# A change to a kernel

A Trainium2 kernel in raw Bass. Each change is traced through the code before it is run; then its result is given, and at the end why.

## The inputs

From the reference program:

~~~python
kernel_name = 'mk_xattn_ffn_d2_seqx_r4_0e161b'
~~~

The reference program's inputs, by name, type and shape:

~~~text
x: float32 [16, 128, 256]
ctx_1024: float32 [16, 128, 256]
mask_Bx1x1xS2_ik0: int32 [16, 1, 1, 128]
L0_xattn_Wq: float32 [256, 256]
L0_xattn_bq: float32 [256]
L0_xattn_Wk: float32 [256, 256]
L0_xattn_bk: float32 [256]
L0_xattn_Wv: float32 [256, 256]
L0_xattn_bv: float32 [256]
L0_xattn_gamma: float32 [256]
L0_xattn_beta: float32 [256]
L0_ffn_Wr: float32 [8, 256]
L0_ffn_br: float32 [8]
L0_ffn_Wl1: float32 [8, 256, 1024]
L0_ffn_bl1: float32 [8, 1024]
L0_ffn_Wl2: float32 [8, 512, 256]
L0_ffn_bl2: float32 [8, 256]
L0_ffn_biases_N: float32 [8]
L1_xattn_Wq: float32 [256, 1024]
L1_xattn_Wk: float32 [256, 1024]
L1_xattn_Wv: float32 [256, 1024]
L1_xattn_Wk_ip: float32 [256, 1024]
L1_xattn_Wv_ip: float32 [256, 1024]
L1_xattn_Wk_ap: float32 [256, 1024]
L1_xattn_Wv_ap: float32 [256, 1024]
L1_xattn_Wo: float32 [1024, 256]
L1_xattn_bo: float32 [256]
L1_xattn_rel_k: float32 [33, 64]
L1_xattn_rel_v: float32 [33, 64]
L1_xattn_alpha: float32 []
L1_xattn_beta: float32 []
L1_ffn_w1: float32 [1024, 256]
L1_ffn_conv_w: float32 [1024, 1, 3]
L1_ffn_conv_b: float32 [1024]
L1_ffn_w2: float32 [256, 1024]
~~~

## The kernel

This version passes the check below. Parts that the changes do not touch are left out, as marked.

~~~python
from contextlib import ExitStack
import itertools
import numpy as np
import concourse.bass as bass
from concourse import mybir
F32 = mybir.dt.float32
BF16 = mybir.dt.bfloat16
I32 = mybir.dt.int32
U32 = mybir.dt.uint32
ALU = mybir.AluOpType
ACT = mybir.ActivationFunctionType
X = mybir.AxisListType.X
P = 128
NB = 16
D = 256
# ... lines 16 to 28 left out
BANDW = P + 2 * MAXREL
NE = 8
# ... lines 31 to 33 left out
ROWS_E = NB * P + P
N_TILES = (NB * P * TOPK + NE * (P - 1)) // P
class Link:
    def __init__(self, eng, sem, per):
        self.eng, self.sem, self.per, self.n, self.base = eng, sem, per, 0, 0
# ... lines 39 to 45 left out
    def wait(self, count):
        apart(self.eng, self.sem, count)
# ... lines 48 to 51 left out
def since(eng, sem, count):
    if isinstance(count, int) and count <= 0:
        return
    eng.wait_ge(sem, count)
def apart(eng, sem, count):
    if not isinstance(count, int):
        count = eng.to_reg(count)
        eng.wait_ge(sem, 1)
    since(eng, sem, count)
def constants():
# ... lines 62 to 66 left out
    row = np.arange(P)
    c["side"] = np.stack([row % STRIP // DH0 == u for u in range(2)], axis=1).astype(np.float32)
    parts = np.zeros((P, 1), np.float32)
# ... lines 70 to 74 left out
    c["list"] = np.tile(e * ROWS_E, (P, 1))
# ... lines 76 to 89 left out
def layer0(nc, t, shared):
    with ExitStack() as ctx:
        early, used = shared["early"], [0]
        def sb(name, shape, dt=F32):
            n = int(np.prod(shape[1:]))
            if dt != F32 or used[0] + n > early.shape[1]:
                return ctx.enter_context(nc.sbuf_tensor(name, shape, dt))
            a = early[:, used[0]:used[0] + n]
            used[0] += n
            if len(shape) == 3:
                a = a.rearrange("p (a b) -> p a b", a=shape[1])
            if len(shape) == 4:
                a = a.rearrange("p (a b c) -> p a b c", a=shape[1], b=shape[2])
            return a
        def ps(name, shape, dt=F32):
            return ctx.enter_context(nc.psum_tensor(name, shape, dt))
        def sem(name):
            shared["semaphores"].append(nc.alloc_semaphore(name=name))
            return shared["semaphores"][-1]
# ... lines 109 to 112 left out
        ident, before, ones = cst("ident"), cst("before"), cst("ones")
# ... lines 114 to 126 left out
        zeros = sb("a_zeros", [P, D])
# ... lines 128 to 163 left out
        count = sb("a_count", [P, NE])
        count_i = sb("a_count_i", [P, NE], I32)
# ... lines 166 to 175 left out
        tr = sb("a_tr", [P, N_TILES])
        text_w = ctx.enter_context(nc.sbuf_tensor("a_text_w", [P, KD, INNER], F32))
        text_c = ctx.enter_context(nc.sbuf_tensor("a_text_c", [P, KD, EARLY_TILES * P], F32))
        text_v = [ctx.enter_context(nc.sbuf_tensor(f"a_text_v{k}", [P, 512], F32)) for k in range(TEXT_BANKS)]
        S = [ps(f"a_S{j}", [P, MT0, P]) for j in range(HPT)]
        M = [ps(f"a_M{j}", [P, 512]) for j in range(2)]
        T = [ps(f"a_T{j}", [P, 512]) for j in range(2)]
# ... lines 183 to 187 left out
        s_in = [sem(f"a_in{p}") for p in range(2)]
        s_mask = [sem(f"a_mask_in{p}") for p in range(2)]
        s_ctx = [sem(f"a_ctx{p}") for p in range(2)]
        s_res = [sem(f"a_res{p}") for p in range(2)]
        s_x1out = [sem(f"a_x1out{p}") for p in range(2)]
        names = ("keep var rstd xn t_mm t_sb q_mm q_sb k_mm k_sb v_mm v_sb s_mm s_max s_exp p_mm p_sb pv_mm ot_sb ot_mm att var1 rstd1 "
# ... lines 194 to 200 stand in the diff
        l_norm, l_out, l_choose, l_fin = (sem("al_" + n) for n in "norm out choose final".split())
        l_norm2 = sem("al_norm2")
        l_pool = [sem(f"al_pool{k}") for k in range(3)]
# ... lines 204 to 217 left out
        def by_batch(steps):
            def run(eng):
                for b in range(6):
                    steps(b, b // 2, b % 2)
                with eng.Fori(3, NB // 2 - 2) as i:
# ... lines 223 to 227 left out
        def there(b):
            return not isinstance(b, int) or 0 <= b < NB
        def rows_of(d, b):
            return d[bass.ds(b, 1)].rearrange("o p d -> (o p) d")
# ... lines 232 to 244 stand in the diff
        def text_store(eng, n, copied, count):
            k, dst, rows, _ = text_part(n)
            eng.wait_ge(copied, count)
            eng.dma_start(dst, rows).then_inc(shared["s_text_out"][k], 16)
        @block.sync
        def _(sp):
# ... lines 251 to 253 left out
            def load(b, p):
                since(sp, g["xn"], b - 1)
                sp.dma_start(x_in[p][:, :], rows_of(t["x"], b)).then_inc(s_in[p], 16)
            def load_mask(b, p):
                since(sp, g["keep"], b - 1)
                sp.dma_start(mask_in[p][:, :], t["mask"][bass.ds(b, 1)].rearrange("o s -> (o s)").partition_broadcast(P))\
# ... lines 260 to 263 left out
            def load_residual(b, p):
                since(sp, g["x1"], b - 1)
                sp.dma_start(x_res[p][:, :], rows_of(t["x"], b)).then_inc(s_res[p], 16)
                sp.dma_start(c_res[p][:, :], rows_of(t["ctx"], b)).then_inc(s_res[p], 16)
            load(0, 0)
            load_context(0, 0)
            load(1, 1)
# ... lines 271 to 275 left out
            load(2, 0)
            load(3, 1)
            load_mask(2, 0)
            load_mask(3, 1)
            def steps(b, i, p):
                if there(b + 2):
                    load_context(b + 2, p)
                if there(b + 4):
                    load(b + 4, p)
# ... lines 285 to 291 left out
                    load_mask(b + 4, p)
                if isinstance(b, int) and b == NB - 4:
                    sp.dma_start(text_w[:, :, :], t["L1_Wv0"].rearrange("(k p) n -> p k n", p=P)).then_inc(s_text, 16)
# ... lines 295 to 306 stand in the diff
        def _(pool):
            nc.gpsimd.memset(zeros[:, :], 0.0).then_inc(s_setup, 1)
            nc.gpsimd.memset(shared["mhalf"][:, :], -0.5).then_inc(s_setup, 1)
# ... lines 310 to 325 left out
                inverse_std(links[n], eps, g[var], g[done], b, n)
            def residual(b, i, p):
                pool.wait_ge(s_res[p], 32 * (i + 1))
# ... lines 329 to 334 stand in the diff
                                                 xn1[p][:, :], None).then_inc(s_sc[p], 16)
            def listing(b, p):
                nc.gpsimd.tensor_copy(shared["slots"][:, bass.ds(b, 1), :].rearrange("p o k -> p (o k)"), slot_i[p][:, :])
                nc.gpsimd.tensor_copy(shared["best_at"][:, bass.ds(b, 1), :].rearrange("p o k -> p (o k)"), best_at[p][:, 0:TOPK])
                apart(pool, g["listed"], b + 1)
                nc.gpsimd.tensor_tensor(listed[:, :, :], listed[:, :, :], hot[p][:, :, :], ALU.add).then_inc(g["listed"], 1)
            def masks(b, i, p):
                pool.wait_ge(s_mask[p], 16 * (i + 1))
                if not isinstance(b, int) or b > 1:
# ... lines 344 to 371 left out
            for p in range(2):
                pool.wait_ge(s_sc[p], 32 * (NB // 2))
        @block.scalar
        def _(act):
# ... lines 376 to 409 left out
            def attended(b):
                act.wait_ge(g["pv_mm"], b + 1)
                since(act, g["ot_mm"], b)
                nc.scalar.activation(oT[:, :, :], T[0][:, :].rearrange("p (m n) -> p m n", m=MT0), ACT.Copy).then_inc(g["ot_sb"], 1)
            def next_rows(b):
                act.wait_ge(g["t1_mm"], b + 1)
                since(act, g["r_mm"], b)
                nc.scalar.activation(xn1T[:, :, :], T[1][:, 0:D].rearrange("p (c n) -> p c n", c=KD), ACT.Copy).then_inc(g["t1_sb"], 1)
# ... lines 418 to 420 left out
            def text_values(halves):
                for n in halves:
                    k, _, rows, bank = text_part(n)
                    act.wait_ge(text_mm, n + 1)
                    since(act, shared["s_text_out"][k], 16 * (n // TEXT_BANKS))
                    nc.scalar.activation(rows, bank, ACT.Copy).then_inc(text_sb, 1)
                    text_store(act, n, text_sb, n + 1 if n < TEXT_BANKS else n - 1)
# ... lines 428 to 431 left out
            def steps(b, i, p):
# ... lines 433 to 450 left out
                if there(b + 2):
                    project(b + 2, p)
# ... lines 453 to 462 stand in the diff
            def transposes(b, p):
                pe.wait_ge(g["xn"], b + 1)
# ... lines 465 to 479 left out
            def keys(b, i, p):
# ... lines 481 to 483 left out
                if isinstance(b, int) and b == 0:
                    pe.wait_ge(s_wk, 32)
                strips(M[1], wk, [cT[p][:, c, :] for c in range(KD)], range(KD), g["k_mm"])
            def values(b, p):
                if isinstance(b, int) and b == 0:
# ... lines 489 to 493 left out
            def scores(b, p):
# ... lines 495 to 497 left out
                for j, r in enumerate(strip):
                    nc.tensor.matmul(S[j][:, :, :], ones_b[r, :], masked[p][r, :].unsqueeze(1).to_broadcast([STRIP, MT0, P]),
# ... lines 500 to 517 left out
            def attend(b, p):
# ... lines 519 to 521 left out
                for m in range(MT0):
                    for k in range(HPT):
                        strip, side = 2 * (m % 2) + k // 2, 2 * (m // 2) + k % 2
                        ins = nc.tensor.matmul(T[0][k * STRIP:(k + 1) * STRIP, m * P:(m + 1) * P], va[p][:, m * HPT + k, :],
                                               pT[strip][:, side, :], start=True, stop=True, tile_position=(0, k * STRIP))
                ins.then_inc(g["pv_mm"], 1)
            def attention(b):
                pe.wait_ge(g["ot_sb"], b + 1)
                for m in range(MT0):
                    ins = nc.tensor.transpose(T[0][:, m * P:(m + 1) * P], oT[:, m, :], ident)
                ins.then_inc(g["ot_mm"], 1)
            def next_rows(b, p):
                pe.wait_ge(g["xn1"], b + 1)
                since(pe, g["picked"], b)
                for c in range(KD):
                    ins = nc.tensor.transpose(T[1][:, c * P:(c + 1) * P], xn1[p][:, c * P:(c + 1) * P], ident)
                ins.then_inc(g["t1_mm"], 1)
            def router(b):
                if isinstance(b, int) and b == 0:
                    pe.wait_ge(s_later, LATER_READY)
                pe.wait_ge(g["t1_sb"], b + 1)
                for c in range(KD):
                    ins = nc.tensor.matmul(T[1][:, D:D + NE], xn1T[:, c, :], wr[:, c, :], start=(c == 0), stop=(c == KD - 1))
                ins.then_inc(g["r_mm"], 1)
            def places(b, p):
                if isinstance(b, int) and b == 0:
                    pe.wait_ge(s_setup, 6)
                pe.wait_ge(g["listed"], b + 1)
                pe.wait_ge(g["hot"], b + 1)
                dst = T[1][:, D + NE:D + 2 * NE]
                for k in range(TOPK):
# ... lines 553 to 559 stand in the diff
                    for k in range(TOPK):
                        ins = nc.tensor.matmul(dst, ones_b[:, :], hot[p][:, k, :], start=False, stop=(k == TOPK - 1))
                ins.then_inc(g["pos_mm"], 1)
            def text_values(halves):
                for n in halves:
                    k, at, w = n % TEXT_BANKS, n // 2 * P, n % 2 * 512
# ... lines 566 to 568 left out
                    since(pe, text_sb, n + 1 - TEXT_BANKS)
# ... lines 570 to 579 left out
            def steps(b, i, p):
                if there(b - 2):
                    attention(b - 2)
                if there(b - 4):
                    places(b - 4, p)
# ... lines 585 to 600 left out
                if there(b - 1):
                    attend(b - 1, 1 - p)
                if there(b + 1):
# ... lines 604 to 613 stand in the diff
        def _(dve):
            dve.wait_ge(s_const, 16)
            norm, out, pick = (Link(dve, s, n) for s, n in ((l_norm, 1), (l_out, 4), (l_choose, 3)))
            fin = Link(dve, l_fin, 17)
            fin.begin(0)
            def norm_stats(b, i, p):
                dve.wait_ge(s_in[p], 16 * (i + 1))
# ... lines 621 to 633 left out
            def keys(b, p):
# ... lines 635 to 637 left out
                for c in range(KD):
                    ins = nc.vector.scalar_tensor_tensor(kT[:, c, :, :], M[1][:, c * P:(c + 1) * P].unsqueeze(1).to_broadcast([P, 2, P]),
# ... lines 640 to 648 left out
            o = T[0][:, :].rearrange("p (h d) -> p h d", h=NH)
# ... lines 650 to 653 left out
            def attention_out(done):
                out.wait(done)
                nc.vector.tensor_tensor(att[:, :, :], o[:, :, 0:DH0], den[:, :].unsqueeze(2).to_broadcast([P, NH, DH0]), ALU.mult)\
                    .then_inc(g["att"], 1)
            def out_rows(b, p):
                if isinstance(b, int) and b == 0:
# ... lines 660 to 682 left out
            def rows_normal(b, i, p):
                dve.wait_ge(g["rstd2"], b + 1)
                since(dve, s_sc[p], 32 * i)
                nc.vector.tensor_scalar(xn1[p][:, :], x1[p][:, :], agg[:, 2, 0:1], rstd[:, 2, 1:2], ALU.subtract, ALU.mult)\
                    .then_inc(g["xn1"], 1)
            def choose_score(b):
                pick.begin(b)
                if isinstance(b, int) and b == 0:
                    fin(nc.vector.tensor_tensor(biases[:, :], br[:, :], pick_bias[:, :], ALU.add))
                dve.wait_ge(g["r_mm"], b + 1)
                nc.vector.tensor_tensor(escore[:, bass.ds(b, 1), :].rearrange("p o e -> p (o e)"), T[1][:, D:D + NE], br[:, :], ALU.add)
                return pick.add(nc.vector.tensor_tensor(biased[:, :], T[1][:, D:D + NE], biases[:, :], ALU.add))
# ... lines 695 to 701 left out
            def choose_hot(b, p, done):
                since(dve, g["pos_mm"], b - 1)
                pick.wait(done)
                nc.vector.tensor_tensor(hot[p][:, :, :], cst("expert").unsqueeze(1).to_broadcast([P, TOPK, NE]),
                                        best_at[p][:, 0:TOPK].unsqueeze(2).to_broadcast([P, TOPK, NE]), ALU.is_equal).then_inc(g["hot"], 1)
            def list_rows(b, p):
                dve.wait_ge(g["pos_mm"], b + 1)
# ... lines 709 to 714 stand in the diff
                apart(dve, g["picked"], b + 1)
                with nc.allow_low_precision(reason="whole numbers below 2 ** 24"):
                    nc.vector.tensor_reduce(slot_i[p][:, :], picked_row[:, :, :], X, ALU.add).then_inc(g["slot"], 1)
# ... lines 718 to 723 left out
            def steps(b, i, p):
                front, ahead, behind, rows_ready, lists = there(b + 3), there(b + 1), there(b - 2), there(b - 3), there(b - 4)
# ... lines 726 to 731 stand in the diff
                if lists:
                    list_slots(b - 4, i - 2, p)
# ... lines 734 to 741 left out
                if behind:
                    rows = out_rows(b - 2, p)
                if there(b):
                    maxima(b, 1)
                if behind:
                    rows = out_stats(rows)
                if rows_ready:
                    best = choose_score(b - 3)
                if behind:
                    out_var(rows)
# ... lines 752 to 759 left out
                if behind:
                    rows = rows_scaled(b - 2)
                if rows_ready:
                    choose_hot(b - 3, 1 - p, best)
                if behind:
                    rows_out(b - 2, i - 1, p, rows)
                    rows_stats(b - 2, p)
            by_batch(steps)(dve)
# ... lines 768 to 774 stand in the diff
            fin(nc.vector.tensor_tensor(cmp8[:, :, :], cst("upto").rearrange("p (a b) -> p a b", a=NE),
                                        ntile[:, :].unsqueeze(1).to_broadcast([P, NE, NE]), ALU.mult))
            fin(nc.vector.tensor_reduce(tile_end[:, :], cmp8[:, :, :], X, ALU.add))
# ... lines 778 to 781 left out
            fin(nc.vector.tensor_tensor(cmpt[:, :, :], tile_end[:, :].unsqueeze(1).to_broadcast([P, N_TILES, NE]),
                                        tt[:, :].unsqueeze(2).to_broadcast([P, N_TILES, NE]), ALU.is_le))
            fin(nc.vector.tensor_reduce(te[:, :], cmpt[:, :, :], X, ALU.add))
            nc.vector.tensor_copy(shared["tile_expert"][:, :], te[:, :])
            fin(nc.vector.tensor_tensor(cmpt[:, :, :], cst("expert").unsqueeze(1).to_broadcast([P, N_TILES, NE]),
                                        te[:, :].unsqueeze(2).to_broadcast([P, N_TILES, NE]), ALU.is_equal))
# ... lines 788 to 794 stand in the diff
            fin.end()
            for n in range(EARLY_HALVES - 4, EARLY_HALVES - 2):
                k, _, rows, bank = text_part(n)
                dve.wait_ge(text_mm, n + 1)
                dve.wait_ge(shared["s_text_out"][k], 16 * (n // TEXT_BANKS))
                nc.vector.tensor_copy(rows, bank).then_inc(text_dv, 1)
def experts(nc, t, shared):
    with ExitStack() as ctx:
        def sb(name, shape, dt=F32):
            return ctx.enter_context(nc.sbuf_tensor(name, shape, dt))
        def ps(name, shape, dt=F32):
            return ctx.enter_context(nc.psum_tensor(name, shape, dt))
        def sem(name):
            shared["semaphores"].append(nc.alloc_semaphore(name=name))
            return shared["semaphores"][-1]
        a, z = CONST_AT["ident"]
# ... lines 811 to 817 stand in the diff
        bias = [sb(f"b_bias{p}", [P, 2 * KH]) for p in range(2)]
        own = [[sb(f"b_w{p}{h}", [P, KD, HE]) for h in range(2)] for p in range(2)]
        out = [sb(f"b_out{p}", [P, D]) for p in range(2)]
        zeros = sb("b_zeros", [P, BANDW])
# ... lines 822 to 828 left out
        RT = ps("b_RT", [P, KD, P])
        Y = ps("b_Y", [P, D])
        s_b2 = sem("b_bias")
# ... lines 832 to 838 stand in the diff
        LOOP_FIRST, LOOP_TILES = 2, N_TILES - 3 - 4
        assert LOOP_TILES == 2 * LAYER1_PARTS == 2 * NH
        def by_tile(steps):
            def run(eng):
                for n in range(4):
                    steps(n, n // 2, n % 2)
                with eng.Fori(LOOP_FIRST, LOOP_FIRST + LOOP_TILES // 2) as i:
# ... lines 846 to 850 left out
        def there(n):
            return not isinstance(n, int) or 0 <= n < N_TILES
        block = ctx.enter_context(nc.Block())
        @block.sync
        def _(sp):
            def load(n, p):
                at = tile_row[0:1, n:n + 1] if isinstance(n, int) else tile_row[0:1, bass.ds(n, 1)]
                row = sp.value_load(at, min_val=0, max_val=NE * ROWS_E - P)
                since(sp, g["rt_mm"], n - 1)
                sp.dma_start(rows[p][:, :], t["lists"][bass.ds(row, P)]).then_inc(s_in[p], 16)
            def store(n, p):
# ... lines 862 to 868 stand in the diff
                    if p == 0:
                        shared["load_layer1"](sp, i - LOOP_FIRST)
                    else:
                        clear(sp, i - LOOP_FIRST)
            def clear(eng, h):
                eng.wait_ge(s_zero, 1)
                for d in t["prob_rows"]:
                    eng.dma_start(d[:, bass.ds(h, 1), :].rearrange("p o n -> p (o n)"), zeros[:, :]).then_inc(s_clear, 16)
# ... lines 877 to 883 left out
        def _(pool):
            for out in shared["s_text_out"]:
                pool.wait_ge(out, 16 * EARLY_HALVES // TEXT_BANKS)
            nc.gpsimd.memset(zeros[:, :], 0.0).then_inc(s_zero, 1)
        @block.scalar
        def _(act):
# ... lines 890 to 904 left out
            def steps(n, i, p):
# ... lines 906 to 909 left out
                if isinstance(n, int) and n == 3:
# ... lines 911 to 915 left out
        def expert_of(eng, n):
            at = tile_expert[0:1, n:n + 1] if isinstance(n, int) else tile_expert[0:1, bass.ds(n, 1)]
            return eng.value_load(at, min_val=0, max_val=NE - 1)
        @block.tensor
        def _(pe):
            pe.wait_ge(shared["s_experts"], shared["experts_ready"])
            def transposes(n, i, p):
                pe.wait_ge(s_in[p], 16 * (i + 1))
                since(pe, g["rt_sb"], n)
                for c in range(KD):
                    ins = nc.tensor.transpose(RT[:, c, :], rows[p][:, c * P:(c + 1) * P], ident)
# ... lines 927 to 944 left out
            def steps(n, i, p):
# ... lines 946 to 954 left out
                for k in range(KH):
                    w = w2[:, bass.ds(e, 1), k, :].rearrange("p o n -> p (o n)")
# ... lines 957 to 960 left out
        def _(dve):
            dve.wait_ge(shared["s_experts"], shared["experts_ready"])
            def combine():
# ... lines 964 to 967 left out
                lk(nc.vector.tensor_tensor(onehot[:, :, :, :], shared["const"][:, a:z].unsqueeze(1).unsqueeze(1).to_broadcast([P, NB, TOPK, NE]),
                                           shared["best_at"][:, :, :].unsqueeze(3).to_broadcast([P, NB, TOPK, NE]), ALU.is_equal))
                flat = onehot[:, :, :, :].rearrange("p b k e -> p (b k) e")
                lk.add(nc.vector.tensor_tensor(chances.rearrange("p (b k) e -> p b k e", b=NB), onehot[:, :, :, :],
                                               shared["escore"][:, :, :].unsqueeze(2).to_broadcast([P, NB, TOPK, NE]), ALU.mult))
                lk(nc.vector.tensor_tensor(shifts, flat, shared["shift"][:, :].unsqueeze(1).to_broadcast([P, NB * TOPK, NE]), ALU.mult))
# ... lines 974 to 979 left out
                lk(nc.vector.tensor_tensor(weights[:, :, :], val, tot.unsqueeze(2).to_broadcast([P, NB, TOPK]), ALU.mult))
                lk.end()
            def bias_columns(n, p, e):
                since(dve, g["silu"], n - 1)
                nc.vector.tensor_copy(bias[p][:, :], b1[:, bass.ds(e, 1), :].rearrange("p o m -> p (o m)")).then_inc(g["bias_sb"], 1)
            def weights(n, p, h, e, free, done):
                since(dve, free, n - 1)
                nc.vector.tensor_copy(own[p][h][:, :, :], w1[:, bass.ds(e, 1), :, h * HE:(h + 1) * HE].rearrange("p o c n -> p (o c) n"))\
# ... lines 988 to 999 left out
                ins.then_inc(g["hid"], 1)
            e_out = expert_of(dve, 0)
            e_ahead = expert_of(dve, 1)
            for p, e in enumerate((e_out, e_ahead)):
                gate_weights(p, p, e)
                bias_columns(p, p, e)
                up_weights(p, p, e)
            dve.wait_ge(g["bias_sb"], 2)
            hidden(0, 0)
            for out_copy in shared["s_text_out"][2:]:
                dve.wait_ge(out_copy, 16 * EARLY_HALVES // TEXT_BANKS)
            combine()
            dve.wait_ge(s_b2, 16)
            def steps(n, i, p):
                nonlocal e_out, e_ahead
                if p == 0:
# ... lines 1016 to 1026 left out
                nc.vector.tensor_tensor(out[p][:, :], Y[:, :], b2[:, bass.ds(e_out, 1), :].rearrange("p o n -> p (o n)"), ALU.add)\
# ... lines 1028 to 1062 left out
EARLY_TILES, TEXT_BANKS = 4, 4
EARLY_HALVES = 2 * EARLY_TILES
# ... lines 1065 to 1074 left out
class Turns:
    def __init__(self):
        self.n, self.bank = 0, 0
# ... lines 1078 to 1080 left out
    def begin(self, b, i, p):
        if not isinstance(b, int) or b == 2 * LOOP_END:
# ... lines 1083 to 1087 left out
        self.n, self.bank = n + 1, 1 - k
        return n, k
class Front:
    def __init__(self, nc, t, shared, sb):
        def sem(name):
            shared["semaphores"].append(nc.alloc_semaphore(name=name))
            return shared["semaphores"][-1]
# ... lines 1095 to 1105 left out
        self.s_in = [sem(f"d_in{p}") for p in range(2)]
# ... lines 1107 to 1109 left out
    def load(self, sp, b, p):
        since(sp, self.g["xn"], b - 1)
        sp.dma_start(self.x_in[p][:, :], self.t["x3"][bass.ds(b, 1)].rearrange("o p d -> (o p) d")).then_inc(self.s_in[p], 16)
# ... lines 1113 to 1133 left out
    def statistics(self, dve, b, i, p):
# ... lines 1135 to 1137 left out
        dve.wait_ge(self.s_in[p], 16 * (i + 1))
# ... lines 1139 to 1151 left out
def attention1(nc, t, shared):
    with ExitStack() as ctx:
        def sb(name, shape, dt=F32):
            return ctx.enter_context(nc.sbuf_tensor(name, shape, dt))
        def ps(name, shape, dt=F32):
            return ctx.enter_context(nc.psum_tensor(name, shape, dt))
        def sem(name):
            shared["semaphores"].append(nc.alloc_semaphore(name=name))
            return shared["semaphores"][-1]
# ... lines 1161 to 1172 left out
        relT = {n: sb(f"c_rel{n}T", [P, NREL]) for n in "kv"}
# ... lines 1174 to 1221 left out
        S = ps("c_S", [P, NH, P])
        T = [ps(f"c_T{k}", [P, 512]) for k in two]
# ... lines 1224 to 1247 left out
        s_in = [sem(f"c_in{p}") for p in two]
# ... lines 1249 to 1263 left out
        def sheared(d, at, step, parts, width):
            part, head, _ = d.ap
            return bass.AP(d.tensor, d.offset + at, [[part[0] + step, parts], [head[0], NH], [1, width]])
        def by_batch(steps):
            def run(eng):
                for b in range(4):
                    steps(b, b // 2, b % 2, b == 0, False)
                with eng.Fori(2, LOOP_END) as i:
# ... lines 1272 to 1276 left out
        def there(b):
            return not isinstance(b, int) or b < NB
        def back(b):
            return not isinstance(b, int) or b >= 0
        def rows_of(d, b):
            return d[bass.ds(b, 1)].rearrange("o p d -> (o p) d")
        block = ctx.enter_context(nc.Block())
        @block.sync
        def _(sp):
            def load(b, p):
                sp.dma_start(x_in[p][:, :], rows_of(t["x1"], b)).then_inc(s_in[p], 16)
            def load_context(b, p):
                sp.dma_start(cT[:, :, p, :], rows_of(t["ctxT"], b).rearrange("p (c n) -> p c n", c=KD)[:, :, 0:TEXT]).then_inc(s_ctx, 16)
            def load_keys(b, p):
                sp.dma_start(kT[:, :, p, TEXT:P], short_kd[:, :, bass.ds(b * NSHORT, NSHORT)]).then_inc(s_kin, 16)
            def load_values(b, p):
                for (a, z), d in zip(STREAMS, value_d):
                    sp.dma_start(v[p][a:z, :], d[bass.ds(b * (z - a), z - a)]).then_inc(s_vin[p], 16)
# ... lines 1295 to 1309 left out
            for p in two:
                load(p, p)
# ... lines 1312 to 1318 left out
            load(2, 0)
# ... lines 1320 to 1332 left out
            for out in shared["s_text_out"]:
                sp.wait_ge(out, 16 * EARLY_HALVES // TEXT_BANKS)
# ... lines 1335 to 1339 left out
            def steps(b, i, p, first, last):
                if there(b + 3):
                    apart(sp, g["x2"], b + 2)
                    load(b + 3, 1 - p)
# ... lines 1344 to 1347 left out
                if not first and there(b + 1):
# ... lines 1349 to 1354 left out
                if isinstance(b, int) and b == NB - 1:
                    for q in two:
                        sp.wait_ge(s_x3[q], 16)
                        feed.load(sp, q, q)
# ... lines 1359 to 1370 left out
        def _(pool):
# ... lines 1372 to 1376 left out
            def gather(b, p):
                apart(pool, g["x2"], b - 1)
                apart(pool, g["pick"], b + 1)
                for k in range(TOPK):
                    nc.gpsimd.indirect_dma_start(picked[p][k][:, :], None, t["expert_out"],
                                                 bass.IndirectOffsetOnAxis(pick[p][:, k:k + 1], 0)).then_inc(s_pick[p], 16)
# ... lines 1383 to 1398 left out
            def tails(b, p):
                pool.wait_ge(g["soft"], 2 * b + 2)
                since(pool, g["bandv"], b)
                nc.gpsimd.tensor_tensor(far[:, :, :], soft[p][:, :, 0:TEXT],
                                        cst("behind_band").unsqueeze(1).to_broadcast([P, NH, TEXT]), ALU.mult).then_inc(g["tails"], 1)
# ... lines 1404 to 1434 left out
        def _(act):
            turns = Turns()
            def empty(dst, view, **kw):
                n, k = turns.next()
                act.wait_ge(g["filled"], n + 1)
                nc.scalar.activation(dst, view(T[k]), ACT.Copy, **kw).then_inc(g["emptied"], 1)
# ... lines 1441 to 1475 left out
            def rows():
# ... lines 1477 to 1564 left out
        def _(pe):
# ... lines 1566 to 1599 left out
            def rows(b, p):
# ... lines 1601 to 1739 left out
        def _(dve):
# ... lines 1741 to 1743 left out
            def rows(b, i, p):
                front.begin(b)
                dve.wait_ge(s_in[p], 16 * (i + 1))
# ... lines 1747 to 1817 left out
            nc.vector.tensor_copy(first_v[:, :], relT["v"][:, 0:1].to_broadcast([P, P])).then_inc(s_steps, 1)
# ... lines 1819 to 1823 left out
            for s in range(1, NS):
                nc.vector.tensor_scalar(coef[:, s, :], tanhs[:, s - 1:s].to_broadcast([P, NH]), 1.0, None, ALU.add).then_inc(s_alpha, 1)
# ... lines 1826 to 1836 left out
            def steps(b, i, p, first, last):
# ... lines 1838 to 1840 left out
                if there(b + 2):
                    rows(b + 2, i + 1, p)
                if not first:
# ... lines 1844 to 1856 left out
def feed_forward(nc, t, shared, out):
    with ExitStack() as ctx:
        def sb(name, shape, dt=F32):
            return ctx.enter_context(nc.sbuf_tensor(name, shape, dt))
        def ps(name, shape, dt=F32):
            return ctx.enter_context(nc.psum_tensor(name, shape, dt))
        def sem(name):
            shared["semaphores"].append(nc.alloc_semaphore(name=name))
            return shared["semaphores"][-1]
# ... lines 1866 to 1895 left out
        s_pad = sem("d_pad")
# ... lines 1897 to 1902 left out
        def by_batch(steps):
            def run(eng):
                for b in range(-3, 4):
                    steps(b, b // 2, b % 2)
                with eng.Fori(2, NB // 2 - 3) as i:
# ... lines 1908 to 1912 left out
        def there(b):
            return not isinstance(b, int) or 0 <= b < NB
        def ahead(b):
            return isinstance(b, int) and b == 0
        def rows_of(d, b):
            return d[bass.ds(b, 1)].rearrange("o p d -> (o p) d")
        def tiles_of(half):
            return [(half * 2 + u + cross * MH // 2, cross, CV[half * 2 + cross][:, u * P:(u + 1) * P]) for u in two for cross in two]
        block = ctx.enter_context(nc.Block())
        @block.sync
        def _(sp):
# ... lines 1924 to 1929 left out
            front.load(sp, 2, 0)
            sp.dma_start(cbias[:, :], t["L1_conv_b"]).then_inc(s_w, 16)
            def steps(b, i, p):
                if there(b + 6):
                    front.load(sp, b + 6, p)
# ... lines 1935 to 1942 left out
        def _(pool):
# ... lines 1944 to 1951 left out
            for p in two:
                nc.gpsimd.memset(hp[p][:, :, 0:1], 0.0).then_inc(s_pad, 1)
                nc.gpsimd.memset(hp[p][:, :, P + 1:P + 2], 0.0).then_inc(s_pad, 1)
# ... lines 1955 to 1965 left out
        def _(act):
# ... lines 1967 to 1974 left out
            def activate(b, p, half):
                if isinstance(b, int) and b == 0 and half == 0:
# ... lines 1977 to 2016 left out
        def _(pe):
            pe.wait_ge(s_id, 1)
            def transposes(b, p):
# ... lines 2020 to 2027 left out
                nc.tensor.matmul(R1, unit1[p][:, 0:1].to_broadcast([P, P]), ident, start=True, stop=True).then_inc(g["row1_mm"], 1)
# ... lines 2029 to 2054 left out
            def scales(b):
                pe.wait_ge(g["inv2"], b + 1)
                nc.tensor.matmul(R2, inv2[:, 0:1].to_broadcast([P, P]), ident, start=True, stop=True).then_inc(g["row2_mm"], 1)
# ... lines 2058 to 2080 left out
        def _(dve):
            out_l = Link(dve, l_out, 1)
            def hidden(b, p):
# ... lines 2084 to 2086 left out
                nc.vector.tensor_tensor(hp[p][:, :, 1:P + 1], H[:, :, :], row1[:, :].unsqueeze(1).to_broadcast([P, MH, P]), ALU.mult)\
# ... lines 2088 to 2102 left out
            def scaled(b, p):
                dve.wait_ge(g["row2_sb"], b + 1)
                nc.vector.tensor_tensor(act_h[p][:, :, :, :], act_h[p][:, :, :, :],
                                        row2[:, :].unsqueeze(1).unsqueeze(3).to_broadcast([P, MH // 2, P, 2]), ALU.mult)\
# ... lines 2107 to 2111 left out
            dve.wait_ge(s_pad, 4)
# ... lines 2113 to 2135 left out
def build(nc, t, out, phases="ABC"):
    with ExitStack() as ctx:
        def sb(name, shape, dt=F32):
            return ctx.enter_context(nc.sbuf_tensor(name, shape, dt))
        shared = {
# ... lines 2141 to 2149 left out
            "tile_row": sb("tile_row", [P, N_TILES], I32),
            "semaphores": [],
            "s_experts": ctx.enter_context(nc.semaphore("s_experts")),
# ... lines 2153 to 2158 stand in the diff
        size = KD * INNER
        shared["layer1"] = weights = {}
        for n, name in enumerate(L1_EARLY):
            weights[name] = shared["early"][:, n * size:(n + 1) * size].rearrange("p (k n) -> p k n", n=INNER)
        def load_layer1(eng, part):
            n = len(L1_EARLY) * size // LAYER1_PARTS
            eng.dma_start(shared["early"][:, bass.ds(part * n, n)], t["L1_early"][:, bass.ds(part * n, n)]).then_inc(shared["s_layer1"], 16)
        shared["load_layer1"] = load_layer1
        shared["b2"] = shared["early"][:, len(L1_EARLY) * size:].rearrange("p (e d) -> p e d", e=NE)
        t["lists"] = nc.dram_tensor("expert_lists", (NE * ROWS_E, D), F32, kind="Internal").ap()
# ... lines 2169 to 2173 left out
        with ExitStack() as moe:
            for name, shape in (("w1", [P, NE, KD, 2 * HE]), ("w2", [P, NE, KH, D]), ("b1", [P, NE, 2 * KH])):
                shared[name] = moe.enter_context(nc.sbuf_tensor("moe_" + name, shape, F32))
            def load_experts(eng, e, half):
                s = shared["s_experts"]
                def one(a):
                    return a[bass.ds(e, 1)]
                rows = slice(half * P, (half + 1) * P)
                eng.dma_start(shared["w1"][:, bass.ds(e, 1), half, :], one(t["L0_Wl1"])[:, rows].rearrange("e p n -> p e n")).then_inc(s, 16)
                ks = slice(half * KH // 2, (half + 1) * KH // 2)
                eng.dma_start(shared["w2"][:, bass.ds(e, 1), ks, :].rearrange("p o k n -> p (o k) n"),
# ... lines 2185 to 2201 left out
def layout1(L1_xattn_Wq, L1_xattn_Wk, L1_xattn_Wv, L1_xattn_Wk_ip, L1_xattn_Wv_ip, L1_xattn_Wk_ap, L1_xattn_Wv_ap, L1_xattn_Wo,
# ... lines 2203 to 2205 left out
    return {
        "L1_early": np.stack([early[n].reshape(KD, P, INNER) for n in L1_EARLY]).transpose(2, 0, 1, 3).reshape(P, -1),
        "L1_Wv0": L1_xattn_Wv, "L1_Wv2": L1_xattn_Wv_ap, "L1_Wo": L1_xattn_Wo, "L1_bo": L1_xattn_bo,
        "L1_relk": np.concatenate([L1_xattn_rel_k.T] * 2), "L1_relv": np.concatenate([L1_xattn_rel_v.T] * 2),
        "L1_relv_rows": np.concatenate([L1_xattn_rel_v[1:]] * BH), "L1_relv_first": L1_xattn_rel_v[0],
        "L1_alphas": np.stack([L1_xattn_alpha, L1_xattn_beta]),
        "L1_w1T": L1_ffn_w1.T, "L1_w2T": crossed_halves(L1_ffn_w2.T), "L1_conv_w": L1_ffn_conv_w.reshape(HID, 3),
        "L1_conv_b": crossed_halves(L1_ffn_conv_b).reshape(MH, P).T,
    }
def layout(x, ctx_1024, mask_Bx1x1xS2_ik0, L0_xattn_Wq, L0_xattn_bq, L0_xattn_Wk, L0_xattn_bk, L0_xattn_Wv, L0_xattn_bv,
# ... lines 2216 to 2218 left out
    arrays = {
        "x": x, "ctx": ctx_1024, "mask": mask_Bx1x1xS2_ik0.reshape(NB, P),
        "L0_wqT": c(L0_xattn_Wq.T), "L0_wkT": c(L0_xattn_Wk.T), "L0_wvT": c(L0_xattn_Wv.T),
        "L0_wrT": c(L0_ffn_Wr.T),
        "L0_bq": L0_xattn_bq.reshape(KD, P).T, "L0_bk": L0_xattn_bk.reshape(KD, P).T, "L0_bv": L0_xattn_bv,
# ... lines 2224 to 2243 left out
~~~

## The check

Each version is built for the chip and then run in the instruction-level simulator with its race detector on. The run must end, and the outputs must be finite and agree with the reference within bounds. A version can fail by a data race, a semaphore race, a deadlock, NaN or inf, wrong values, a read of memory that it has not written, or a refusal by the build. The simulator fills memory that was never written with NaN and refuses most reads of bytes that still belong to an earlier tile. The race detector takes semaphore waits and drains, with what follows from them, as order. Queue order serves between TensorE's matmuls and transposes, except in the row-tile case below; on another engine it does not order a compute instruction's write after an earlier compute instruction's read, whatever the distance. It also counts as data races, when nothing orders them, two engines on one PSUM bank and 32-partition quadrant, reads included; two matmuls from different row tiles of one tiling mode into one bank and quadrant; and two Pool instructions in which different Q7 cores both read or both write the same 16 partitions, the cores being counted from each operand's start partition. A wait on an engine's compute instruction covers its earlier compute instructions. Most reads of SBUF or PSUM bytes last written under another tensor's name are refused, padding included.

## Change 1, to the kernel above

~~~diff
--- before.py
+++ after.py
@@ -194,7 +194,8 @@
                  "x1 var2 rstd2 xn1 t1_mm t1_sb r_mm esc hot pos_mm picked slot listed res")
         g = {n: sem("a_" + n) for n in names.split()}
         s_sc = [sem(f"a_scatter{p}") for p in range(2)]
-        s_pad = [sem(f"a_pad{k}") for k in range(2)]
+        s_pad = sem("a_pad")
+        s_tiles = sem("a_tiles")
         s_count = sem("a_count")
         s_text = sem("a_text")
         text_mm, text_sb, text_dv = sem("a_text_mm"), sem("a_text_sb"), sem("a_text_dv")
@@ -232,13 +233,12 @@
         def text_halves(b):
             return {NB: range(0, 1), NB + 1: range(1, 3), NB + 2: range(3, 4)}[b]
         block = ctx.enter_context(nc.Block())
-        def pad(eng, first):
+        def pad(eng):
             eng.wait_ge(s_count, 1)
-            for e in range(first, NE, 2):
-                n = eng.value_load(count_i[0:1, e:e + 1], min_val=0, max_val=NB * P)
-                eng.dma_start(t["lists"][bass.ds(n + e * ROWS_E, P)], zeros[:, :]).then_inc(s_pad[first], 16)
-        def padded(eng, first):
-            eng.wait_ge(s_pad[first], 16 * NE // 2)
+            for e in range(NE):
+                n = eng.value_load(count_i[0:1, e:e + 1], min_val=0, max_val=NE * ROWS_E - 2 * P)
+                eng.dma_start(t["lists"][bass.ds(n, 2 * P)].rearrange("(p o) d -> p o d", o=2),
+                              zeros[:, :].unsqueeze(1).to_broadcast([P, 2, D])).then_inc(s_pad, 16)
         def text_part(n):
             k, at, w = n % TEXT_BANKS, n // 2 * P, n % 2 * 512
             return k, t["values"][0][at:at + P, w:w + 512], text_v[k][:, :], S[k][:, :, :].rearrange("p m n -> p (m n)")
@@ -295,12 +295,17 @@
                     sp.dma_start(text_c[:, :, :], t["text_ctxT"].rearrange("p (c n) -> p c n", c=KD)[:, :, 0:EARLY_TILES * P])\
                         .then_inc(s_text, 16)
             by_batch(steps)(sp)
-            pad(sp, 0)
+            pad(sp)
+            sp.wait_ge(s_tiles, 1)
+            for p in range(2):
+                row = sp.value_load(shared["tile_row"][0:1, p:p + 1], min_val=0, max_val=NE * ROWS_E - P)
+                if p == 0:
+                    sp.wait_ge(s_pad, 16 * NE)
+                    for q in range(2):
+                        sp.wait_ge(s_sc[q], 32 * (NB // 2))
+                sp.dma_start(shared["rows"][p][:, :], t["lists"][bass.ds(row, P)]).then_inc(shared["s_rows"][p], 16)
             for n in range(EARLY_HALVES - 4, EARLY_HALVES - 2):
                 text_store(sp, n, text_dv, n - 3)
-            padded(sp, 0)
-            for out in shared["s_text_out"][:2]:
-                sp.wait_ge(out, 16 * EARLY_HALVES // TEXT_BANKS)
             for p in range(2):
                 sp.wait_ge(s_x1out[p], 16 * (NB // 2))
         @block.gpsimd
@@ -329,6 +334,8 @@
                 nc.gpsimd.tensor_tensor(c_res[p][:, :], c_res[p][:, :], bv[:, :], ALU.add)
                 nc.gpsimd.tensor_tensor(x_res[p][:, :], x_res[p][:, :], beta[:, :], ALU.add).then_inc(g["res"], 1)
             def scatter(b, p):
+                if isinstance(b, int) and b == NB - 1:
+                    pool.wait_ge(s_pad, 16 * NE)
                 apart(pool, g["slot"], b + 1)
                 for k in range(TOPK):
                     nc.gpsimd.indirect_dma_start(t["lists"], bass.IndirectOffsetOnAxis(slot_i[p][:, k:k + 1], 0),
@@ -453,10 +460,8 @@
                 if isinstance(b, int) and b >= NB:
                     text_values(text_halves(b))
             by_batch(steps)(act)
-            pad(act, 1)
             text_values(range(EARLY_HALVES - 2, EARLY_HALVES))
             exp_scores()
-            padded(act, 1)
         @block.tensor
         def _(pe):
             pe.wait_ge(s_const, 16)
@@ -553,7 +558,7 @@
                     nc.tensor.matmul(dst, ones_b[:, :], listed[:, k, :], start=(k == 0), stop=False)
                 for k in range(TOPK):
                     ins = nc.tensor.matmul(dst, before_b[:, :], hot[p][:, k, :], start=False, stop=(k == TOPK - 1))
-                if isinstance(b, int) and b == NB - 1:
+                if isinstance(b, int) and b >= NB - 2:
                     dst = T[1][:, D + 2 * NE:D + 3 * NE]
                     for k in range(TOPK):
                         nc.tensor.matmul(dst, ones_b[:, :], listed[:, k, :], start=(k == 0), stop=False)
@@ -604,10 +609,10 @@
                     values(b + 1, 1 - p)
                 if there(b + 2):
                     transposes(b + 2, p)
+                if isinstance(b, int) and b == NB + 2:
+                    places(b - 3, 1 - p)
                 if isinstance(b, int) and b >= NB:
                     text_values(text_halves(b))
-                if isinstance(b, int) and b == NB + 2:
-                    places(b - 3, 1 - p)
             by_batch(steps)(pe)
             text_values(range(EARLY_HALVES - 4, EARLY_HALVES))
         @block.vector
@@ -709,6 +714,9 @@
                 nc.vector.tensor_tensor(picked_row[:, :, :], hot[p][:, :, :],
                                         T[1][:, D + NE:D + 2 * NE].unsqueeze(1).to_broadcast([P, TOPK, NE]), ALU.mult)\
                     .then_inc(g["picked"], 1)
+            def list_ends(b):
+                if isinstance(b, int) and b == NB - 2:
+                    nc.vector.tensor_copy(count_i[:, :], T[1][:, D + 2 * NE:D + 3 * NE]).then_inc(s_count, 1)
             def list_slots(b, i, p):
                 since(dve, s_sc[p], 32 * i)
                 since(dve, g["listed"], b)
@@ -726,6 +734,7 @@
                 if behind:
                     den = denominators(b - 2)
                 if lists:
+                    list_ends(b - 4)
                     list_rows(b - 4, p)
                 if rows_ready:
                     rows_normal(b - 3, i - 2 + p, 1 - p)
@@ -768,7 +777,6 @@
             list_rows(NB - 1, 1)
             fin(nc.vector.tensor_tensor(count[:, :], T[1][:, D + 2 * NE:D + 3 * NE], cst("list"), ALU.subtract))
             list_slots(NB - 1, NB // 2 - 1, 1)
-            nc.vector.tensor_copy(count_i[:, :], count[:, :]).then_inc(s_count, 1)
             fin(nc.vector.tensor_tensor(cmp16[:, :, :], count[:, :].unsqueeze(2).to_broadcast([P, NE, NB]),
                                         cst("sizes").unsqueeze(1).to_broadcast([P, NE, NB]), ALU.is_gt))
             fin(nc.vector.tensor_reduce(ntile[:, :], cmp16[:, :, :], X, ALU.add))
@@ -788,7 +796,7 @@
             fin(nc.vector.tensor_tensor(cmpt[:, :, :], cmpt[:, :, :], shift[:, :].unsqueeze(1).to_broadcast([P, N_TILES, NE]), ALU.mult))
             fin(nc.vector.tensor_reduce(tr[:, :], cmpt[:, :, :], X, ALU.add))
             fin(nc.vector.scalar_tensor_tensor(tr[:, :], tt[:, :], float(P), tr[:, :], ALU.mult, ALU.add))
-            nc.vector.tensor_copy(shared["tile_row"][:, :], tr[:, :])
+            nc.vector.tensor_copy(shared["tile_row"][:, :], tr[:, :]).then_inc(s_tiles, 1)
             fin(nc.vector.tensor_reduce(negmax[:, :], escore[:, :, :], X, ALU.max))
             nc.vector.tensor_tensor(escore[:, :, :], escore[:, :, :], negmax[:, :].unsqueeze(2).to_broadcast([P, NB, NE]), ALU.subtract)\
                 .then_inc(g["esc"], 1)
@@ -811,7 +819,7 @@
         ident = shared["const"][:, a:z]
         w1, w2, b1, b2 = (shared[n] for n in ("w1", "w2", "b1", "b2"))
         tile_expert, tile_row = shared["tile_expert"], shared["tile_row"]
-        rows = [sb(f"b_rows{p}", [P, D]) for p in range(2)]
+        rows = shared["rows"]
         rowsT = [sb(f"b_rowsT{p}", [P, KD, P]) for p in range(2)]
         gate = [sb(f"b_gate{p}", [P, KH, P]) for p in range(2)]
         hidT = [sb(f"b_hidT{p}", [P, KH, P]) for p in range(2)]
@@ -832,7 +840,7 @@
         s_zero = sem("b_zero")
         l_combine = sem("bl_combine")
         s_clear = sem("b_clear")
-        s_in = [sem(f"b_in{p}") for p in range(2)]
+        s_in = shared["s_rows"]
         s_out = [sem(f"b_out_{p}") for p in range(2)]
         names = "rt_mm rt_sb g_mm u_mm bias_sb w_gate w_up silu hid y_mm y_sb"
         g = {n: sem("b_" + n) for n in names.split()}
@@ -862,7 +870,8 @@
                 sp.wait_ge(g["y_sb"], n + 1)
                 sp.dma_start(t["expert_out"][bass.ds(n * P, P)], out[p][:, :]).then_inc(s_out[p], 16)
             def steps(n, i, p):
-                load(n, p)
+                if not isinstance(n, int) or n >= 2:
+                    load(n, p)
                 if there(n - 3):
                     store(n - 3, 1 - p)
                 if not isinstance(n, int):
@@ -2153,6 +2162,8 @@
             "s_layer1": ctx.enter_context(nc.semaphore("s_layer1")),
             "s_short": ctx.enter_context(nc.semaphore("s_short")),
             "short": sb("short_context", [P, KD * NB * NSHORT]),
+            "rows": [sb(f"first_rows{p}", [P, D]) for p in range(2)],
+            "s_rows": [ctx.enter_context(nc.semaphore(f"s_rows{p}")) for p in range(2)],
             "s_text_out": [ctx.enter_context(nc.semaphore(f"s_text_out{k}")) for k in range(TEXT_BANKS)],
             "early": sb("early", [P, len(L1_EARLY) * KD * INNER + NE * D]),
         }
~~~

### Trace

1. The diff in order.
- Semaphores: `s_pad[2]` becomes one `s_pad`, and `s_tiles` is new.
- `pad`: all eight experts on one queue. Each DMA writes 2P rows of `t["lists"]` from `zeros`, starting at `count_i`.
- SP tail: `pad(sp)`, a wait on `s_tiles`, then two row loads into `shared["rows"]`, which increment `shared["s_rows"]`. `padded` and the waits on `s_text_out[:2]` go.
- Pool `scatter`: a wait on `s_pad` for batch NB-1.
- ACT: its `pad` and `padded` go.
- PE `places`: the totals in T[1] columns D+2NE to D+3NE are now made for b >= NB-2. The call `places(b - 3, 1 - p)` moves ahead of the text matmuls.
- DVE: new `list_ends`, called before `list_rows`. The final `count_i` copy goes, and the `tile_row` copy increments `s_tiles`.
- Experts: `rows` and `s_in` come from `shared`, and `load` is skipped for n of 0 and 1. The build adds two [P, D] tiles and two semaphores.

2. Do the pad ranges fit? ROWS_E is 16*128 + 128 = 2176, so `lists` has 17408 rows. The line `count = T[1] - cst("list")` shows that the PSUM total already includes e*2176. After batches 0 to 14 an expert has at most 15*128 = 1920 rows. Its pad covers 256 rows, ending at 1920 + 256 = 2176 at most, exactly the end of its list. The largest start is 7*2176 + 1920 = 17152, which equals `NE * ROWS_E - 2 * P`.
Batch 15 adds m <= 128 rows over the zeros. The zeros needed after the end reach at most n14 + m + 127 <= n14 + 255, which is inside the pad. The arithmetic holds.

3. Is the padding DMA legal? The destination `(p o) d -> p o d` is p step 512, o step 256, d step 1. The source is [P, 2, D] with a middle step of 0. The SBUF partition comes from dim 0 only, and a source may repeat, as the Trainium skill's DMA page says of broadcasts. Each HBM element is named once. Legal.

4. Is scatter 15 ordered after the pads? Each pad adds 16, so eight add 128, and Pool waits `s_pad` for 16*8 = 128 before batch 15's two scatters. Scatters of batches up to 14 write rows below n14, disjoint from the pads. Different experts' pads do not overlap. This is ordered, provided that `count_i` holds the batch-14 totals.

5. Could that wait close a cycle? SP reaches `pad` after its batch steps and needs `s_count`, which DVE gives at step b = 18, before batch 15's `slot`. The printed SP waits ahead of the pads do not need scatter 15. DVE's `list_slots(NB - 1, 7, 1)` needs `s_sc[1]` at 32*7 = 224, from scatters 1 to 13. No cycle appears.

6. Who writes what `list_ends` reads, and what orders it? The new lines are
`if isinstance(b, int) and b == NB - 2: nc.vector.tensor_copy(count_i[:, :], T[1][:, D + 2 * NE:D + 3 * NE]).then_inc(s_count, 1)`.
There is no wait here. The writer is PE's `places(14)`, whose last matmul increments `g["pos_mm"]` to 15. The wait for it is `dve.wait_ge(g["pos_mm"], b + 1)`, the first line of `list_rows`. The call order is `list_ends(b - 4)` and then `list_rows(b - 4, p)`, so the wait stands behind the read.

7. Does an earlier DVE wait cover it? At step 18, `behind` is there(16), false, so `denominators` is not called. `list_ends(14)` is the step's first action.
Going back into step 17, `choose_hot(14, ...)` has `since(dve, g["pos_mm"], b - 1)`, a wait for 13 only. `list_rows(13)` waited for 14. `choose_score(14)` waits for `r_mm` 15, from the router, which is not `places(14)`.
After `choose_hot(14)` come only `rows_out(15)` and `rows_stats(15)`, whose bodies are left out. Their names and arguments concern layer rows of batch 15.

8. Could PE have finished `places(14)` earlier through some other chain? `places(14)` is called in PE step 18 and waits `g["hot"]` for 15. The increment to 15 is the one on `choose_hot(14)` itself, in DVE step 17. So PE starts these matmuls only after that, alongside DVE's last two helpers, and no printed wait carries their completion back to DVE. The matmuls for `pos` and the totals, in bank T[1], and the DVE copy out of T[1] are concurrent.
The bank is the same and both use all quadrants. The Trainium skill's PSUM page names a TensorE write with a VectorE read there as a collision, whatever the columns.

9. What else can the early copy do? Those columns are first written by `places(14)` among the printed lines, so a copy that runs first could take unwritten or unrelated values into `count_i`. Depending on timing that would also show as a bad read or bad pad rows. The missing edge itself does not depend on timing.

10. Is the second use of the total columns safe? `places(15)` needs `hot` at 16, and `choose_hot(15)` comes after `list_ends(14)` on DVE. A wait on it covers the earlier copy, so this rewrite is ordered. The final `count` read comes after `list_rows(NB - 1, 1)`, which waits for `pos_mm` 16. Moving `places` ahead of the text matmuls touches T[1] against the S banks only.

11. The early row loads. `tile_row` is written and signalled by `s_tiles`, and SP waits for 1 before both value loads. Before the first DMA it waits for `s_pad` 128 and for both `s_sc` at 256, so all list rows have landed. In the experts phase, tiles 0 and 1 wait for 16 on `s_rows[p]`, and tile 2 raises it to 32 after `rt_mm` 1. The counts agree.

12. The removed `s_text_out[:2]` waits. Pool takes all four up in the experts phase before its memset, while DVE waits only for `[2:]` before `combine`. Whether an experts tile lands on `text_v[0]` or `text_v[1]` depends on allocations left out, so this stays open. `zeros` is safe, since SP waits for all pads.

13. Weighing. List arithmetic, pad order and row loads close. The fault met first is `list_ends(14)` reading T[1] before the `pos_mm` wait in `list_rows`, against PE's `places(14)`. It is missing on every schedule, so the detector should report a data race on that PSUM bank. A refused read of unwritten columns is the nearest alternative, if DVE wins and that check fires first.

Verdict before the run: it fails with a data race (chance of passing: 5 in 100).

### Result

The version failed with a data race.

~~~text
PsumBankConflict: PSUM bank conflict (core 0): DVE READ(a_T1) and the earlier PE WRITE(a_T1) both use PSUM bank 7, partitions 0-31, and nothing orders them: the earlier instruction is PE instruction #1090 and engine DVE is only synchronized with PE instructions through #1078.
Prior Instruction I-2817 :  PE Matmult out=[dt.float32@a_T1_set+272:[[512, 128], [1, 8]]] in=[dt.bfloat16@a_hot0_set+8:[[16, 128], [1, 8]], dt.bfloat16@a_ones_set:[[128, 128], [1, 128]]] start_tensor_calc=False stop_tensor_calc=True tile_size=(128, 128) tile_position=(0, 0)  update:S[a_pos_mm]++1
Current Instruction I-3614 : DVE TensorCopy out=[dt.int32@a_count_i_set:[[8, 128], [1, 8]]] in=[dt.float32@a_T1_set+272:[[512, 128], [1, 8]]]  update:S[a_count]++1
~~~

## Trying a fix

Step 6 found it: I-3614 is the `count_i` copy in `list_ends(14)`; I-2817, PE instruction #1090, is the last total matmul of `places(14)`, beyond DVE's horizon #1078. The copy needs its own wait for `pos_mm` 15, keeping it before `picked`.

~~~diff
--- before.py
+++ after.py
@@ -717,4 +717,5 @@
             def list_ends(b):
                 if isinstance(b, int) and b == NB - 2:
+                    dve.wait_ge(g["pos_mm"], b + 1)
                     nc.vector.tensor_copy(count_i[:, :], T[1][:, D + 2 * NE:D + 3 * NE]).then_inc(s_count, 1)
             def list_slots(b, i, p):
~~~

The wait for 15 orders every matmul of `places(14)` before the copy, and `list_rows` already made the same wait, so no cycle is added. Later PE writes to T[1] follow `picked` 15 or `hot` 16, both after the copy. The removed `s_text_out` waits and the left-out allocations remain the open risk: a second fault there could have been hidden. Chance of passing: 80 in 100.

The patched version failed with a data race.

~~~text
RaceCondition: Single-core race (core 0)
WRITE(b_w11) without proper synchronization with prior op READ(a_text_v0) that updates s_text_out0 to 32, but this WRITE only waited on s_text_out0 >= 16. The prior op is SDMA packets on HWDGE queue of SP (qSPDynamicHW) engines 0,1,2,3,4,5,6,7,8,9,10,11,12,13,14,15 (#147 on engine 0).
Prior Instruction I-458 :  SP DMACopy wait:S[a_text_dv]>=1 out=[dt.float32@values0_set+262144:[[1024, 128], [1, 512]]] in=[dt.float32@a_text_v0_set:[[512, 128], [1, 512]]] queue=qSPDynamicHW mode=Copy oob_is_err=True cce_op=AluOpType.bypass single_packet=False ant_dge_precooked=True  update:S[s_text_out0]+=16
Current Instruction I-4676 : DVE TensorCopy out=[dt.float32@b_w11_set:[[1024, 128], [1, 1024]]] in=[dt.float32@moe_w1_set:R[DVE_tmp_4681][[16384, 128], [1024, 2], [1, 512]]]  update:S[b_w_up]++1
~~~

### A second try, on top of the first

The first fault is gone; another that it hid shows. I-458 is SP's `text_store` of n = 4 (offset 262144 = 256 * 1024), reading `text_v[0]` and raising `s_text_out` 0 to 32. I-4676 is DVE's write of `own[1][1]` in the experts phase, likely from `up_weights`, on those bytes. DVE knows only 16, from its own `16 * (n // TEXT_BANKS)` before the n = 4 copy. Its later waits take only `[2:]`, and stand behind `up_weights`. The change set this off by deleting SP's waits on `s_text_out[:2]`. A repair can bring the 32 to every writer of these bytes. SP's wait before layer0 ends does so for banks 0 and 1, the n = 5 store included; DVE's alone would leave other engines open.

~~~diff
--- before.py
+++ after.py
@@ -307,4 +307,6 @@
             for n in range(EARLY_HALVES - 4, EARLY_HALVES - 2):
                 text_store(sp, n, text_dv, n - 3)
+            for out in shared["s_text_out"][:2]:
+                sp.wait_ge(out, 16 * EARLY_HALVES // TEXT_BANKS)
             for p in range(2):
                 sp.wait_ge(s_x1out[p], 16 * (NB // 2))
~~~

Banks 0 and 1 each get two stores, n = 0 and 4, n = 1 and 5, so 32 is reached, and SP issues the second ones just above the waits; no cycle appears. The end of layer0 likely carries the order to DVE, as it did before the change. Banks 2 and 3 keep DVE's and Pool's waits, but the new shared tiles likely shift layer0's tiles, so an overlap there remains the main risk. Chance of passing: 80 in 100.

The patched version passed the check.

The run confirms both hunks together; the run of the first try had already shown the `pos_mm` wait to close its race. That the end of `layer0` carries SP's wait to DVE rests on lines that are left out; the pass bears it out for the write that the message names. The patched version was not run on a chip. The patch cures both faults, but takes back the removal of the `[:2]` waits, so SP again holds the end of layer0 for those stores. That DVE's wait alone "would leave other engines open" is a guess: the message shows only DVE. A wait on DVE for the full count of bank 0 before the second `up_weights` would also order the write that the message names; writes by other engines would need an order of their own.

## Why change 1 failed

Two rules decide. Two engines on one PSUM bank and quadrant need an order, by the check's text and the Trainium skill's PSUM page. Before the change, the `count_i` copy read `count` in SBUF; the totals in PSUM were read only by the subtraction into `count`, which stood after `list_rows(NB - 1, 1)`, whose wait covered it.

The second fault, which the first hid, is one of reuse: an engine may overwrite bytes that DMAs read only after each of those DMAs has completed, and a wait for the full completion count can show it, on the writing engine or on another engine whose order reaches it. By the check's text only waits and drains, with what follows from them, give that order. SP's `[:2]` loop gave it before the change. The second hunk of the repair brings it back.

A chip could be harmed by the first fault, depending on timing: the PSUM page gives a TensorE write beside a VectorE read there as `PSUM_COLLISION` with wrong data, and an early copy also gives `count_i` wrong list ends, so zeros could land on the wrong rows. The second could store expert weights in place of values, if the DMA were still reading `text_v[0]`.

The trace in hindsight. The trace's forecast was right, and steps 6 to 8 decided it. The recounts hold: 1920 + 256 = 2176, 17152 as the largest start, 128 for eight pads. Step 7 rested on the left-out bodies of `rows_out` and `rows_stats`; the first message settles that they bring no covering wait. Step 9's alternative of a refused read did not come first.

Step 12 left the removed `s_text_out` waits open. The second message settles it for `text_v[0]`: an experts tile does land there, and the wait for bank 0 was needed or had to be replaced. For `text_v[1]` no run shows an overlap. The first try's forecast named this risk and passed it by; the patched version closes it.

To carry over. When a change adds a read of another engine's result, as here of PSUM in a helper called ahead of an existing one, check whether the semaphore wait that covers the producing instruction stands only behind the new read, and count what the reading engine has already waited for at that point. When it removes a wait at the end of a phase, look for each engine's first write in the next phase that may reuse those bytes, and for a full-count wait ahead of it, on that engine or on another whose order reaches it.
